# A change to a kernel

A Trainium2 kernel in raw Bass. Each change is traced through the code before it is run; then its result is given, and at the end why.

## The inputs

The reference program's inputs, by name, type and shape:

~~~text
x: float32 [64, 128, 128]
ctx_768: float32 [64, 77, 96]
mask_1x1xSxS2_bk0: bool [1, 1, 128, 77]
L0_xattn_ln_gamma: float32 [128]
L0_xattn_ln_beta: float32 [128]
L0_xattn_Wq: float32 [128, 1024]
L0_xattn_Wkv: float32 [96, 2048]
L0_xattn_Wo: float32 [1024, 128]
L0_xattn_bo: float32 [128]
L0_ffn_ln_gamma: float32 [128]
L0_ffn_ln_beta: float32 [128]
L0_ffn_fc1_q: int32 [128, 512]
L0_ffn_fc1_scales: float32 [1, 512]
L0_ffn_fc1_bias: float32 [512]
L0_ffn_fc2_q: int32 [512, 128]
L0_ffn_fc2_scales: float32 [4, 128]
L0_ffn_fc2_bias: float32 [128]
L1_xattn_Wq: float32 [128, 512]
L1_xattn_Wk: float32 [96, 512]
L1_xattn_Wv: float32 [96, 512]
L1_xattn_Wo: float32 [512, 128]
L1_xattn_bo: float32 [128]
L1_ffn_W1: float32 [512, 128]
L1_ffn_b1: float32 [512]
L1_ffn_W2: float32 [128, 512]
L1_ffn_b2: float32 [128]
L2_xattn_Wq: float32 [128, 1024]
L2_xattn_Wk: float32 [96, 1024]
L2_xattn_Wv: float32 [96, 1024]
L2_xattn_Wo: float32 [1024, 128]
L2_xattn_bo: float32 [128]
L2_ffn_gate_W: float32 [128, 8]
L2_ffn_W1: float32 [8, 128, 64]
L2_ffn_b1: float32 [8, 64]
L2_ffn_W2: float32 [8, 64, 128]
L2_ffn_b2: float32 [8, 128]
L2_ffn_Ws1: float32 [128, 64]
L2_ffn_bs1: float32 [64]
L2_ffn_Ws2: float32 [64, 128]
L2_ffn_bs2: float32 [128]
L2_ffn_route_scale: float32 []
L3_xattn_Wq: float32 [128, 128]
L3_xattn_bq: float32 [128]
L3_xattn_Wk: float32 [96, 128]
L3_xattn_bk: float32 [128]
L3_xattn_Wv: float32 [96, 128]
L3_xattn_bv: float32 [128]
L3_ffn_W1: float32 [8, 128, 512]
L3_ffn_b1: float32 [8, 512]
L3_ffn_W2: float32 [8, 512, 128]
L3_ffn_b2: float32 [8, 128]
L3_ffn_Wr: float32 [128, 8]
L3_ffn_br: float32 [8]
L3_ffn_gamma: float32 [128]
L3_ffn_beta: float32 [128]
~~~

## The kernel

This version passes the check below. Parts that the changes do not touch are left out, as marked.

~~~python
from contextlib import ExitStack
import numpy as np
import concourse.bass as bass
import concourse.mybir as mybir
F32 = mybir.dt.float32
F32R = mybir.dt.float32r
BF16 = mybir.dt.bfloat16
ALU = mybir.AluOpType
ACT = mybir.ActivationFunctionType
AX = mybir.AxisListType
ds = bass.ds
P = 128
# ... lines 13 to 16 left out
GT = 4
# ... lines 18 to 23 left out
    def __init__(self, sem, credit=0):
        self.sem, self.credit, self.base = sem, credit, credit
# ... lines 26 to 31 left out
        self.sem, self.base, self.credit, self.total = sem, base, credit, total
    def at(self, n):
        return n + self.base
    def free(self, n):
        return n + 1 + (self.base - self.credit)
def for_groups(eng, body, peel=1):
# ... lines 38 to 42 left out
def three_passes(eng, out, lhs, rhs, start=True, stop=True):
    eng.matmul(out, lhs[0], rhs[0], start=start, stop=False)
    eng.matmul(out, lhs[0], rhs[1], start=False, stop=False)
    return eng.matmul(out, lhs[1], rhs[0], start=False, stop=stop)
def bc(ap, n):
    return ap.unsqueeze(2).broadcast_to([ap.shape[0], ap.shape[1], n])
class Core:
    def __init__(self, nc, ctx, ins, out):
        self.nc, self.ctx, self.ins, self.out = nc, ctx, ins, out
# ... lines 52 to 68 left out
    def sb(self, ctx, name, shape, dt):
        return ctx.enter_context(self.nc.sbuf_tensor(name, shape, dt))
# ... lines 71 to 84 left out
        for who, sem, credit in self.credits:
            if who == owner:
                eng.sem_inc(sem, credit)
class Chain:
    def __init__(self, claim):
        self.claim, self.n = claim, 0
    def step(self, eng, ins):
        ins.then_inc(self.claim.sem, 1)
        self.n += 1
        eng.wait_ge(self.claim.sem, self.claim.at(self.n))
class LayerNorm:
    def __init__(self, core, twice=False, bias=None, dest=None, once=None):
        self.dest = dest or (lambda g, k: core.z[:, k, :])
        self.core, self.twice, self.bias = core, twice, bias
# ... lines 99 to 109 left out
        self.bias_added = core.claim("bias_added", GROUPS) if bias is not None else None
    def vector_stats(self, eng, g):
        c = self.core
        for k in range(GT):
            eng.bn_stats(c.stats[:, k, :], c.x[:, ds(GT * g + k, 1), :].rearrange("p a d -> p (a d)"))\
# ... lines 115 to 119 left out
    def pool(self, eng, g):
        c, n = self.core, 0
        def step(ins):
            nonlocal n
            ins.then_inc(self.rstd_step.sem, 1)
# ... lines 125 to 136 left out
    def pool_bias(self, eng, g):
        if self.bias is None:
# ... lines 139 to 141 left out
        xg = c.x[:, ds(GT * g, GT), :]
# ... lines 143 to 146 left out
        eng.tensor_tensor(xg, xg, self.bias[:, :].unsqueeze(1).broadcast_to([P, GT, P]), ALU.add)\
           .then_inc(self.bias_added.sem, 1)
    def vector_z(self, eng, g):
        c = self.core
        eng.wait_ge(self.rstd_step.sem, self.rstd_step.at(self.pool_steps * g + self.pool_steps))
        for k in range(GT):
            xk = c.x[:, ds(GT * g + k, 1), :].rearrange("p a d -> p (a d)")
# ... lines 154 to 166 left out
class BatchStats:
# ... lines 168 to 170 left out
        self.core = core
# ... lines 172 to 179 left out
    def mean_of(self, b):
        return self.mv[:, ds(b, 1), :].rearrange("p a s -> p (a s)")[:, 0:1]
    def rstd_of(self, b):
        return self.rstd[:, ds(b, 1)]
    def vector(self, eng):
        row = lambda t, b: t[:, ds(b, 1), :].rearrange("p a d -> p (a d)")
# ... lines 186 to 202 left out
    def scalar(self, eng):
        for q in range(self.PARTS):
            part = slice(self.TILES * q, self.TILES * (q + 1))
            eng.wait_ge(self.aggr_ready.sem, self.aggr_ready.at(self.TILES * (q + 1)))
            eng.activation(self.rstd[:, part], self.mv[:, part, 1], ACT.Sqrt, bias=self.core.eps[:, 0:1])\
               .then_inc(self.std_ready.sem, 1)
    def wait(self, eng, part=PARTS - 1):
        eng.wait_ge(self.rstd_ready.sem, self.rstd_ready.at(part + 1))
class SavedLayerNorm(LayerNorm):
    def __init__(self, core, batch, bias=None, dest=None):
        self.core, self.batch, self.bias, self.once = core, batch, bias, None
        self.dest = dest or (lambda g, k: core.z[:, k, :])
        self.z_ready = core.claim("z_ready", GT * GROUPS)
        self.bias_added = core.claim("bias_added", GROUPS) if bias is not None else None
    def vector_stats(self, eng, g):
        pass
    def pool(self, eng, g):
        pass
    def vector_z(self, eng, g):
        for k in range(GT):
            b = GT * g + k
            eng.tensor_scalar(self.dest(g, k), self.core.x[:, ds(b, 1), :].rearrange("p a d -> p (a d)"),
                              self.batch.mean_of(b), self.batch.rstd_of(b), ALU.subtract, ALU.mult)\
               .then_inc(self.z_ready.sem, 1)
# ... lines 227 to 237 left out
class Setup(Phase):
# ... lines 239 to 242 left out
        self.core = core
        ctx = core.ctx
        self.scope = ExitStack()
        core.ct_scope = ExitStack()
        ctx.callback(core.ct_scope.close)
        core.ct_hi = core.sb(core.ct_scope, "ct_hi", [CDIM, BATCH * KEYS], F32R)
        core.ct_lo = core.sb(core.ct_scope, "ct_lo", [CDIM, BATCH * KEYS], F32R)
# ... lines 250 to 260 left out
    def sync(self, eng):
        c = self.core
        for q in range(4):
            b = slice(16 * q, 16 * q + 16)
            eng.dma_start(self.rows[:, b, :], c.ins["ctx_768"][b].rearrange("b k c -> k b c"))\
               .then_inc(self.ctx_loaded.sem, 16)
    def load_x(self, eng):
        c = self.core
        for q in range(8):
            b = slice(8 * q, 8 * q + 8)
            eng.dma_start(c.x[:, b, :], c.ins["x"][b].rearrange("b t d -> t b d"))\
# ... lines 272 to 278 left out
        eng.affine_select(out=c.ident[:, :], in_=c.ident[:, :], compare_op=ALU.not_equal, fill=1.0,
                          base=0, pattern=[[-1, P]], channel_multiplier=1)\
# ... lines 281 to 316 left out
class CrossAttention(Phase):
    def __init__(self, core, name, heads, wq, wk, wv, wo, bo, before, twice=False,
                 gamma=None, beta=None, mask=None, setup=None):
        self.core, self.name, self.heads, self.before = core, name, heads, before
        self.setup = setup
        self.src = dict(wq=wq, wk=wk, wv=wv, wo=wo, bo=bo, gamma=gamma, beta=beta, mask=mask)
        self.masked, self.affine = mask is not None, gamma is not None
        H = heads
        self.rows = H * KEYS
        self.chunks = -(-self.rows // P)
        self.uses = -(-self.chunks // GT)
        self.banks = [6, 6, 4] if H == 16 else [4, 4]
        self.NB = len(self.banks)
        self.pairs = H // 2
        self.half = H // 2
        self.cyc = 2 * GT * self.uses + 1
        sb, ctx = core.sb, ExitStack()
        self.scope = ctx
        n = lambda s: f"{name}_{s}"
        self.mt_hi = sb(ctx, n("mt_hi"), [CDIM, H, P], F32R)
        self.mt_lo = sb(ctx, n("mt_lo"), [CDIM, H, P], F32R)
        self.vo_hi = sb(ctx, n("vo_hi"), [CDIM, H, P], F32R)
        self.vo_lo = sb(ctx, n("vo_lo"), [CDIM, H, P], F32R)
        self.bias = sb(ctx, n("bias"), [P, P], F32)
# ... lines 341 to 350 left out
        self.mx = sb(ctx, n("mx"), [P, H], F32)
        self.sm = sb(ctx, n("sm"), [P, H], F32)
        self.rs = sb(ctx, n("rs"), [P, H], F32)
        with ExitStack() as prep:
            self.wq = sb(prep, n("wq"), [P, H * HEAD], F32)
            self.wk = sb(prep, n("wk"), [CDIM, H * HEAD], F32)
            self.wv = sb(prep, n("wv"), [CDIM, H * HEAD], F32)
            self.wo = sb(prep, n("wo"), [P, self.pairs, P], F32)
            self.wt = sb(prep, n("wt"), [P, 2, P + 2 * CDIM], F32)
        self.keys = sb(ctx, n("keys"), [P, 2, GT, H, KEYS], F32)
        self.vals_t = sb(ctx, n("vals_t"), [P, 2, GT, H, KEYS], F32)
        ctx.close()
        T = BATCH
        cl = core.claim
# ... lines 365 to 373 left out
        self.ln = LayerNorm(core, twice, self.bias)
        self.proj_done = cl("proj_done", 2 * H * GROUPS)
        self.proj_copied = cl("proj_copied", 2 * H * GROUPS, credit=2, owner="scalar")
# ... lines 377 to 406 left out
    def sync(self, eng):
        s = self.src
        if not self.setup:
            eng.wait_ge(self.before.sem, self.before.at(1))
        sem = self.w_loaded.sem
# ... lines 412 to 414 left out
        with self.core.nc.allow_non_contiguous_dma("single columns"):
# ... lines 416 to 420 left out
            eng.dma_start(self.bias[:, :], s["bo"].partition_broadcast(P)).then_inc(self.bias_loaded.sem, 16)
        if self.setup:
            self.setup.load_x(eng)
# ... lines 424 to 434 left out
    def project(self, eng, g, k, j):
        c = self.core
        hi, lo = (self.vo_hi, self.vo_lo) if k >= 2 else (self.mt_hi, self.mt_lo)
        cols = ds(GCOLS * g, GCOLS)
# ... lines 439 to 457 left out
    def scores(self, eng, t, zt, keys, first=False):
# ... lines 459 to 476 left out
    def tensor(self, eng):
        c, H = self.core, self.heads
# ... lines 479 to 513 left out
        eng.wait_ge(self.proj_copied.sem, self.proj_copied.at(2 * H))
# ... lines 515 to 552 left out
    def copy_proj(self, eng, g, par, k, j, first=False):
# ... lines 554 to 560 left out
    def copy_zt(self, eng, par, u, slot):
        c = self.core
        eng.wait_ge(self.t_done.sem, self.t_done.at(u + 1))
        if self.affine:
            eng.activation(self.zt[:, par, :], c.ps_t[:, slot, :], ACT.Identity,
                           scale=self.gb[:, 0:1], bias=self.gb[:, 1:2]).then_inc(self.t_copied.sem, 1)
# ... lines 567 to 584 left out
    def scalar(self, eng):
        c, H = self.core, self.heads
# ... lines 587 to 611 left out
        def body(g, par, left):
            last = left == 0
            for k in range(GT):
# ... lines 615 to 617 left out
                if more and H == 8:
# ... lines 619 to 624 left out
                if more and H > 8:
# ... lines 626 to 638 left out
    def shift(self, eng, t, par):
# ... lines 640 to 642 left out
        for b in range(self.NB):
# ... lines 644 to 648 left out
            if self.masked:
                eng.tensor_tensor(dest, bank, self.mask_add[:, :].unsqueeze(1).broadcast_to([P, nh, KEYS]),
# ... lines 651 to 661 left out
    def normalise(self, eng, t, par):
        H = self.heads
        e = self.e[:, par, :].rearrange("p (h k) -> p h k", h=H)
# ... lines 665 to 675 left out
    def residual(self, eng, t, k):
        c = self.core
        eng.wait_ge(self.sum_done.sem, self.sum_done.at(t + 1))
        xt = c.x[:, ds(t, 1), :].rearrange("p a d -> p (a d)")
        eng.tensor_tensor(xt, c.ps_o[:, (k % 2) * P:(k % 2 + 1) * P], xt, ALU.add)\
           .then_inc(self.res_done.sem, 1)
    def vector(self, eng):
# ... lines 683 to 697 left out
        if not self.setup:
# ... lines 699 to 708 left out
        if self.setup:
            self.setup.wait_x(eng)
# ... lines 711 to 722 left out
                    eng.wait_ge(self.ln.bias_added.sem, self.ln.bias_added.at(g + 1))
                if not last and k == 1:
                    self.ln.vector_z(eng, g + 1)
                if more:
                    self.normalise(eng, t + 1, (k + 1) % 2)
                if not (last and k >= 2):
                    self.shift(eng, t + 2, k % 2)
                self.residual(eng, t, k)
                if left > 1 and k == GT - 1:
                    self.ln.vector_stats(eng, g + 2)
        for_groups(eng, body)
        eng.wait_ge(self.res_done.sem, self.res_done.at(BATCH))
        eng.sem_inc(self.done.sem, 1)
    def gpsimd(self, eng):
        eng.wait_ge(self.before.sem, self.before.at(1))
        self.ln.pool(eng, 0)
        eng.wait_ge(self.bias_loaded.sem, self.bias_loaded.at(16))
        self.ln.pool_bias(eng, 0)
        with eng.Fori(1, GROUPS) as g:
            self.ln.pool(eng, g)
# ... lines 743 to 751 stand in the diff
        G, C = GROUPS, self.C
        self.zt_turned = cl("zt_turned", G)
        self.zt_copied = cl("zt_copied", G)
        self.zt_hi_done = cl("zt_hi_done", G)
        self.zt_split = cl("zt_split", G)
        self.hid_done = cl("hid_done", C * G)
        self.act_done = cl("act_done", C * G)
        self.out_done = cl("out_done", G)
        self.added = cl("added", G, credit=2, owner="vector")
        self.done = cl("phase_done", 1)
    def buffers(self, ctx, n):
        sb = self.core.sb
        self.zt = sb(ctx, n + "zt", [P, GT * P], F32)
        self.zt_parts = [sb(ctx, f"{n}zt{h}", [P, 2, GT * P], F32R) for h in ("hi", "lo")]
        self.hid = sb(ctx, n + "hid", [P, 2, self.C, GT * P], F32)
    def hbank(self, c):
        return self.core.bank(c % self.RING)
    def obank(self, par):
        return self.core.bank(6 + par)
    def turn_z(self, eng, g, par):
        c = self.core
        eng.wait_ge(self.ln.z_ready.sem, self.ln.z_ready.at(GT * g + GT))
        for k in range(GT):
            mm = eng.transpose(c.bank(5)[:, k * P:(k + 1) * P], c.z[:, k, :], c.ident[:, :])
        mm.then_inc(self.zt_turned.sem, 1)
    def hidden(self, eng, g, par, first=False):
        eng.wait_ge(self.zt_split.sem, self.zt_split.at(g + 1))
        z = [p[:, par, :] for p in self.zt_parts]
        for c in range(self.C):
            if c >= self.RING:
                eng.wait_ge(self.act_done.sem, self.act_done.at(self.C * g + c - self.RING + 1))
            elif not first:
                older = max(j for j in range(self.C) if j % self.RING == c)
                eng.wait_ge(self.act_done.sem, self.act_done.at(self.C * (g - 1) + older + 1))
            w = self.widths[c]
            three_passes(eng, self.hbank(c)[0:w, :],
                         [q[:, c * P:c * P + w] for q in self.w1], z).then_inc(self.hid_done.sem, 1)
    def wait_hidden(self, eng, g):
        eng.wait_ge(self.act_done.sem, self.act_done.at(self.C * (g + 1)))
    def output(self, eng, g, par, tiles=range(GT)):
        if 0 in tiles:
            self.wait_hidden(eng, g)
            eng.wait_ge(self.added.sem, self.added.free(g))
# ... lines 795 to 805 stand in the diff
        pass
    def tensor_walk(self, eng):
        self.turn_z(eng, 0, 0)
        self.hidden(eng, 0, 0, True)
        self.turn_gates(eng, 0, 0, range(5))
        self.turn_z(eng, 1, 1)
        def step(g, par, left):
            if left > 0:
                self.hidden(eng, g + 1, 1 - par)
                self.turn_gates(eng, g + 1, 1 - par, (0, 1))
            if left > 1:
                self.turn_z(eng, g + 2, par)
            self.output(eng, g, par, (0, 1))
            if left > 0:
                self.turn_gates(eng, g + 1, 1 - par, (2, 3))
            self.output(eng, g, par, (2, 3))
            if left > 0:
                self.turn_gates(eng, g + 1, 1 - par, (4,))
        for_groups(eng, step)
    def copy_zt(self, eng, g, par, first=False):
        if not first:
# ... lines 827 to 829 left out
        if self.affine is not None:
            ins = eng.activation(self.zt[:, :], src, ACT.Identity, scale=self.affine[:, 0:1],
                                 bias=self.affine[:, 1:2])
        else:
            ins = eng.activation(self.zt[:, :], src, ACT.Copy)
        ins.then_inc(self.zt_copied.sem, 1)
    def activate(self, eng, g, par, first=False):
        eng.wait_ge(self.added.sem, self.added.free(g))
        for c in range(self.C):
            w = self.widths[c]
            eng.wait_ge(self.hid_done.sem, self.hid_done.at(self.C * g + c + 1))
            eng.activation(self.hid[0:w, par, c, :], self.hbank(c)[0:w, :], self.func,
                           bias=self.b1[0:w, c:c + 1]).then_inc(self.act_done.sem, 1)
# ... lines 843 to 861 left out
    def apply_gates(self, eng, g, par, which=range(5)):
        pass
    def add_output(self, eng, g, par):
# ... lines 865 to 868 left out
        xg = c.x[:, ds(GT * g, GT), :]
# ... lines 870 to 902 left out
class SiluFfn(Hidden):
    F = 512
    def __init__(self, core, before):
        self.core = core
        self.i = {k[len("L0_ffn_"):]: v for k, v in core.ins.items() if k.startswith("L0_ffn_")}
        C = self.F // P
        sb, ctx = core.sb, ExitStack()
        self.affine = sb(ctx, "f0_gb", [P, 2], F32)
        self.b1 = sb(ctx, "f0_b1", [P, C], F32)
        self.bias = sb(ctx, "f0_b2", [P, P], F32)
# ... lines 913 to 915 left out
        self.w2 = self.s2 = sb(ctx, "f0_w2", [P, C, P], F32)
        self.w1 = [sb(ctx, f"f0_w1{h}", [P, self.F], F32R) for h in ("hi", "lo")]
        self.once = sb(ctx, "f0_once", [P, GT, P], F32)
        self.setup(before, [P] * C, ACT.Silu, LayerNorm(core, True, self.bias, once=self.once))
# ... lines 920 to 923 left out
    def sync(self, eng):
        i = self.i
        eng.wait_ge(self.before.sem, self.before.at(1))
        with self.core.nc.allow_non_contiguous_dma("small columns"):
            for dst, src in (
# ... lines 929 to 935 left out
                    (self.bias[:, :], i["fc2_bias"].partition_broadcast(P))):
# ... lines 937 to 939 left out
    def vector(self, eng):
# ... lines 941 to 950 left out
        eng.tensor_scalar(self.bias[:, :], self.bias[:, :], 0.5, None, ALU.mult).then_inc(p.sem, 1)
# ... lines 952 to 965 left out
class QuantFfn(Phase):
    F = 512
    def __init__(self, core, before):
        self.core, self.before = core, before
        i = core.ins
        self.src = {k: i["L1_ffn_" + k] for k in ("W1", "b1", "W2", "b2")}
        self.C = C = self.F // P
        sb, ctx = core.sb, ExitStack()
# ... lines 974 to 978 left out
        self.bias = sb(ctx, n("b2"), [P, P], F32)
# ... lines 980 to 991 left out
        cl, G = core.claim, GROUPS
        self.loaded = cl("w_loaded", 16 * 4)
        self.ln = LayerNorm(core, False, self.bias,
                            lambda g, k: self.zall[:, ds(GT * g + k, 1), :].rearrange("p a d -> p (a d)"))
# ... lines 996 to 1012 left out
    def sync(self, eng):
        s, sem = self.src, self.loaded.sem
        eng.wait_ge(self.before.sem, self.before.at(1))
        with self.core.nc.allow_non_contiguous_dma("small columns"):
# ... lines 1017 to 1019 left out
            eng.dma_start(self.bias[:, :], s["b2"].partition_broadcast(P)).then_inc(sem, 16)
# ... lines 1021 to 1033 left out
    def scales(self, eng, n):
        mx, neg_mn = self.all[:, 1 + n, 0:1], self.all[:, 1 + n, 1:2]
        sc = lambda j: self.sc[:, n, j:j + 1]
        do = lambda ins: self.chain.step(eng, ins)
# ... lines 1038 to 1055 left out
    def ranges(self, eng, n, g, src):
        eng.tensor_reduce(self.rng[:, n, 0, ds(g, 1)], src, AX.X, ALU.max).then_inc(self.ranged.sem, 1)
        eng.tensor_reduce(self.rng[:, n, 1, ds(g, 1)], src, AX.X, ALU.min, negate=True)\
# ... lines 1059 to 1062 left out
    def vector(self, eng):
        c, C = self.core, self.C
        do = lambda ins: self.chain.step(eng, ins)
# ... lines 1066 to 1079 left out
        with eng.Fori(0, GROUPS - 1) as g:
# ... lines 1081 to 1083 left out
            self.ranges(eng, 0, g, self.zall[:, ds(GT * g, GT), :].rearrange("p k d -> p (k d)"))
# ... lines 1085 to 1091 left out
        def quantise_z(g, par):
            self.quantise(eng, 0, self.zall[:, ds(GT * g, GT), :].rearrange("p k d -> p (k d)"),
# ... lines 1094 to 1114 left out
        def step(g, par, left):
# ... lines 1116 to 1118 left out
            xg = c.x[:, ds(GT * g, GT), :].rearrange("p k d -> p (k d)")
# ... lines 1120 to 1124 left out
    def ranges_h(self, eng, g, par):
        h = self.h[:, par].rearrange("p c t -> p (c t)")
        eng.tensor_reduce(self.rng[:, 1, 0, ds(g, 1)], h, AX.X, ALU.max).then_inc(self.ranged.sem, 1)
        eng.tensor_reduce(self.rng[:, 1, 1, ds(g, 1)], h, AX.X, ALU.min, negate=True)\
           .then_inc(self.ranged.sem, 1)
    def tensor(self, eng):
        c, C = self.core, self.C
# ... lines 1132 to 1144 left out
        def hidden(g, n, first=False):
            for k in range(C):
                if not first:
                    eng.wait_ge(self.act_done.sem, self.act_done.at(C * (n - 1) + k + 1))
                eng.matmul(c.bank(k), self.wt[:, 0, k, :], self.zqt[:, ds(GT * P * g, GT * P)],
# ... lines 1150 to 1174 left out
    def scalar(self, eng):
        c, C = self.core, self.C
# ... lines 1177 to 1182 left out
        def copy_z(g, par):
            eng.wait_ge(self.zq_turned.sem, self.zq_turned.at(g + 1))
            eng.activation(self.zqt[:, ds(GT * P * g, GT * P)],
                           c.bank(5 + par)[:, 0:GT * P // 2].bitcast(BF16), ACT.Copy)\
               .then_inc(self.zqt_ready.sem, 1)
        def gelu(n, par):
            for k in range(C):
                eng.wait_ge(self.hid_done.sem, self.hid_done.at(C * n + k + 1))
                eng.activation(self.h[:, par, k, :], c.bank(k), ACT.Gelu, scale=self.sc[:, 0, 4:5],
                               bias=self.b1[:, k:k + 1]).then_inc(self.act_done.sem, 1)
# ... lines 1193 to 1211 left out
class TopTwo:
    def __init__(self, core, ctx, name, chain, parts=P, tiles=BATCH):
        sb, self.shape = core.sb, [parts, tiles, 8]
# ... lines 1215 to 1217 left out
        self.one = [sb(ctx, n(f"one{j}"), self.shape, F32) for j in range(2)]
# ... lines 1219 to 1222 left out
    def gpsimd(self, eng, ready):
        for e in range(8):
            ins = eng.memset(self.rank[:, e:e + 1], float(8 - e))
        ins.then_inc(ready.sem, 1)
    def vector(self, eng, score):
        do = lambda ins: self.chain.step(eng, ins)
        rank = self.rank[:, :].unsqueeze(1).broadcast_to(self.shape)
        tmp = self.tmp[:, :, :]
        for j in range(2):
            src = score if j == 0 else self.rest[:, :, :]
            do(eng.tensor_reduce(self.best[:, j, :], src, AX.X, ALU.max))
            do(eng.tensor_tensor(tmp, src, bc(self.best[:, j, :], 8), ALU.is_ge))
            do(eng.tensor_tensor(tmp, tmp, rank, ALU.mult))
            do(eng.tensor_reduce(self.first[:, j, :], tmp, AX.X, ALU.max))
            do(eng.tensor_tensor(self.one[j][:, :, :], rank, bc(self.first[:, j, :], 8), ALU.is_equal))
            if j == 0:
                do(eng.tensor_scalar(tmp, self.one[0][:, :, :], -1e30, None, ALU.mult))
                do(eng.tensor_tensor(self.rest[:, :, :], tmp, score, ALU.add))
class GatedFfn(Hidden):
    E = 8
    H = 64
    RING = 3
    def __init__(self, core, before):
        self.core = core
        i = {k[len("L2_ffn_"):]: v for k, v in core.ins.items() if k.startswith("L2_ffn_")}
        self.i = i
        sb, ctx = core.sb, ExitStack()
        n = lambda s: "f2_" + s
        self.C = 5
# ... lines 1252 to 1258 stand in the diff
        self.w2 = sb(ctx, n("w2"), [P, 5, P], F32)
        self.w1 = [sb(ctx, n("w1" + h), [P, 4 * P + self.H], F32R) for h in ("hi", "lo")]
        self.chain = Chain(core.claim("gate_step", 60))
# ... lines 1262 to 1279 stand in the diff
        self.logit_done = cl("logit_done", 1)
        self.exp_ready = cl("exp_ready", 1)
        self.w_ready = cl("wt_ready", 1)
        self.gates_ready = cl("gates_ready", 1)
        self.gate_staged = cl("gate_staged", G)
        self.gate_turned = cl("gate_turned", 5 * G)
        self.gate_taken = cl("gate_taken", 5 * G, credit=2, owner="vector")
    def staged_z(self, g, k):
        return self.hid[:, self.par, 0, k * P:(k + 1) * P]
    def sync(self, eng):
        i, sem = self.i, self.loaded.sem
        eng.wait_ge(self.before.sem, self.before.at(1))
        ld = lambda dst, src: eng.dma_start(dst, src).then_inc(sem, 16)
        with self.core.nc.allow_non_contiguous_dma("small columns"):
            ld(self.w1f[:, 0:4 * P].rearrange("d (e h) -> d e h", h=self.H), i["W1"].rearrange("e d h -> d e h"))
            ld(self.w1f[:, 4 * P:], i["Ws1"])
            for c in range(4):
                ld(self.w2[:, c, :], i["W2"][2 * c:2 * c + 2].rearrange("e h d -> (e h) d"))
            ld(self.w2[0:self.H, 4, :], i["Ws2"])
            for s in range(2):
                ld(self.b1[self.H * s:self.H * (s + 1), 0:4],
# ... lines 1301 to 1311 stand in the diff
            self.ln.pool_bias(eng, g)
# ... lines 1313 to 1320 stand in the diff
        eng.wait_ge(self.loaded.sem, self.loaded.at(16 * self.loads))
        def turn(g, par):
            eng.wait_ge(self.ln0.z_ready.sem, self.ln0.z_ready.at(GT * g + GT))
            eng.wait_ge(self.zs_copied.sem, self.zs_copied.free(g))
            for k in range(GT):
                mm = eng.transpose(c.ps_t[:, par, k * P:(k + 1) * P],
                                   self.hid[:, par, 0, k * P:(k + 1) * P], c.ident[:, :])
            mm.then_inc(self.zs_turned.sem, 1)
        turn(0, 0)
        def step(g, par, left):
            if left > 0:
                turn(g + 1, 1 - par)
            eng.wait_ge(self.zs_copied.sem, self.zs_copied.at(g + 1))
            for k in range(GT):
                mm = eng.matmul(c.ps_o[:, ds(self.E * GT * g + self.E * k, self.E)],
                                self.zs[:, par, k * P:(k + 1) * P], self.gw[:, :], start=True, stop=True)
            if left == 0:
                mm.then_inc(self.logit_done.sem, 1)
        for_groups(eng, step)
        eng.wait_ge(self.w_ready.sem, self.w_ready.at(1))
        eng.wait_ge(self.gates_ready.sem, self.gates_ready.at(1))
        self.tensor_walk(eng)
    def turn_gates(self, eng, g, par, which):
        c = self.core
        eng.wait_ge(self.gate_staged.sem, self.gate_staged.at(g + 1))
        for j in which:
            eng.wait_ge(self.gate_taken.sem, self.gate_taken.free(5 * g + j))
            o = c.bank(3 + (5 * par + j) % 2)
            for k in range(GT):
# ... lines 1350 to 1353 left out
                else:
                    mm = eng.transpose(o[0:self.E, k * P:(k + 1) * P], self.gate_g[:, par, k, :, 0],
                                       c.ident[:, :])
            mm.then_inc(self.gate_turned.sem, 1)
    def stage_gates(self, eng, g, par):
        eng.activation(self.gate_g[:, par].rearrange("p k e h -> p (k e) h"),
                       bc(self.gates[:, ds(GT * g, GT), :].rearrange("p k e -> p (k e)"), self.H),
                       ACT.Copy).then_inc(self.gate_staged.sem, 1)
    def scalar(self, eng):
        c = self.core
        eng.wait_ge(self.before.sem, self.before.at(1))
        eng.wait_ge(self.loaded.sem, self.loaded.at(16 * self.loads))
        self.batch.scalar(eng)
        def step(g, par, left):
            eng.wait_ge(self.zs_turned.sem, self.zs_turned.at(g + 1))
            eng.activation(self.zs[:, par], c.ps_t[:, par, :], ACT.Copy).then_inc(self.zs_copied.sem, 1)
        for_groups(eng, step)
        eng.wait_ge(self.logit_done.sem, self.logit_done.at(1))
        eng.activation(self.score[:, :, :].rearrange("p b e -> p (b e)"), c.ps_o[:, :], ACT.Exp, scale=-1.0)\
           .then_inc(self.exp_ready.sem, 1)
        eng.wait_ge(self.gates_ready.sem, self.gates_ready.at(1))
        self.stage_gates(eng, 0, 0)
        self.stage_gates(eng, 1, 1)
        self.scalar_walk(eng)
    def apply_gates(self, eng, g, par, which=range(5)):
        c = self.core
        for j in which:
            eng.wait_ge(self.gate_turned.sem, self.gate_turned.at(5 * g + j + 1))
            o = c.bank(3 + (5 * par + j) % 2)
            if j < 4:
                eng.wait_ge(self.act_done.sem, self.act_done.at(5 * g + j + 1))
# ... lines 1385 to 1391 stand in the diff
        do = lambda ins: self.chain.step(eng, ins)
        eng.wait_ge(self.before.sem, self.before.at(1))
        self.batch.vector(eng)
        def form(g, par, left):
            self.par = par
            eng.wait_ge(self.zs_turned.sem, self.zs_turned.at(g - 1))
            self.ln0.vector_z(eng, g)
        for_groups(eng, form)
        eng.wait_ge(self.loaded.sem, self.loaded.at(16 * self.loads))
        hi, lo = self.w1
        do(eng.tensor_copy(hi[:], self.w1f[:]))
        do(eng.tensor_tensor(lo[:], self.w1f[:], hi[:].bitcast(F32), ALU.subtract))
        eng.sem_inc(self.w_ready.sem, 1)
        sc = self.score[:, :, :]
        eng.wait_ge(self.exp_ready.sem, self.exp_ready.at(1))
        do(eng.tensor_scalar(sc, sc, 1.0, None, ALU.add))
        do(eng.reciprocal(sc, sc))
        do(eng.tensor_scalar(sc, sc, self.rs[:, 0:1], None, ALU.mult))
        eng.wait_ge(self.rank_ready.sem, self.rank_ready.at(1))
        self.top.vector(eng, sc)
        best, first = self.top.best, self.top.first
# ... lines 1413 to 1422 left out
class WideAttention(Phase):
    def __init__(self, core, before):
        self.core, self.before = core, before
        i = {k[len("L3_xattn_"):]: v for k, v in core.ins.items() if k.startswith("L3_xattn_")}
        self.i = i
        sb, ctx = core.sb, ExitStack()
# ... lines 1429 to 1436 left out
        self.bias = sb(ctx, n("bv"), [P, P], F32)
# ... lines 1438 to 1446 left out
        cl, G = core.claim, GROUPS
        self.loaded = cl("w_loaded", 16 * 6)
        self.ln = LayerNorm(core, False, self.bias)
# ... lines 1450 to 1464 left out
    def sync(self, eng):
        i, sem = self.i, self.loaded.sem
        eng.wait_ge(self.before.sem, self.before.at(1))
        with self.core.nc.allow_non_contiguous_dma("small columns"):
            for dst, src in ((self.wq, i["Wq"]), (self.wk, i["Wk"]), (self.wv, i["Wv"]),
                             (self.bq, i["bq"].unsqueeze(1)), (self.bk, i["bk"].unsqueeze(1)),
                             (self.bias, i["bv"].partition_broadcast(P))):
# ... lines 1472 to 1478 left out
    def tensor(self, eng):
# ... lines 1480 to 1482 left out
        def prepare(g, par, first=False):
            cols = ds(GCOLS * g, GCOLS)
# ... lines 1485 to 1501 left out
        def scores(g, par, first=False):
# ... lines 1503 to 1529 left out
    def scalar(self, eng):
# ... lines 1531 to 1533 left out
        def prepare(g, par):
            for n in range(5):
                eng.wait_ge(self.made.sem, self.made.at(5 * g + n + 1))
                dst, src, bias = ((self.zt[:, par], c.bank(0), None),
# ... lines 1538 to 1541 left out
                if bias is None:
                    ins = eng.activation(dst, src, ACT.Copy)
                else:
                    ins = eng.activation(dst, src, ACT.Identity, bias=bias[:, 0:1])
                ins.then_inc(self.copied.sem, 1)
# ... lines 1547 to 1576 left out
    def vector(self, eng):
        c = self.core
        do = lambda ins: self.chain.step(eng, ins)
# ... lines 1580 to 1591 left out
        def step(g, par, left):
# ... lines 1593 to 1599 left out
            eng.wait_ge(self.ln.bias_added.sem, self.ln.bias_added.at(g + 1))
            xg = c.x[:, ds(GT * g, GT), :].rearrange("p k d -> p (k d)")
            eng.tensor_tensor(xg, c.bank(7), xg, ALU.add).then_inc(self.added.sem, 1)
            if left > 0:
                self.softmax_back(eng, g + 1, 1 - par)
        for_groups(eng, step)
        eng.wait_ge(self.added.sem, self.added.at(GROUPS))
        eng.sem_inc(self.done.sem, 1)
class RoutedFfn(Phase):
    E = 8
    F = 512
    U = 2 * GT
    AHEAD = 3
    HIDDEN_BANKS = (0, 1, 4, 5)
    def __init__(self, core, before):
        self.core, self.before = core, before
        self.i = {k[len("L3_ffn_"):]: v for k, v in core.ins.items() if k.startswith("L3_ffn_")}
        core.ct_scope.close()
        sb, ctx, E, F = core.sb, ExitStack(), self.E, self.F
        n = lambda s: "f3_" + s
        self.C = C = F // P
# ... lines 1621 to 1627 stand in the diff
        self.beta = sb(ctx, n("beta"), [P, P], F32)
        self.ones = sb(ctx, n("ones"), [P, P], F32)
        self.batch = BatchStats(core, ctx, n("x"))
        self.mr = sb(ctx, n("mean_rstd"), [P, BATCH], F32)
        self.zmean = sb(ctx, n("zmean"), [P, BATCH], F32)
# ... lines 1633 to 1639 stand in the diff
        self.z = sb(ctx, n("z"), [P, 2, GT, P], F32)
        self.y = sb(ctx, n("y"), [P, 2, GT, P], F32)
        self.chain = Chain(core.claim("route_step", 60))
        with ExitStack() as early:
            self.wf = sb(early, n("wf"), [P, E * F], F32)
            self.top = TopTwo(core, early, n("top"), self.chain, BATCH, 1)
            self.score = sb(early, n("score"), [BATCH, 1, E], F32)
            self.choice = sb(early, n("choice"), [BATCH, 4], F32)
        self.zt = sb(ctx, n("zt"), [P, GT * P], F32)
        self.ztp = [sb(ctx, n("zt" + h), [P, 2, GT * P], F32R) for h in ("hi", "lo")]
        self.h = sb(ctx, n("h"), [P, 4, F], F32)
        self.ht = sb(ctx, n("ht"), [P, 2, F], F32)
# ... lines 1652 to 1657 stand in the diff
        self.w1_high = cl("act_step", 1)
        self.biased = cl("biased", NU)
        self.mr_ready = cl("mr_ready", 1)
        self.means_done = cl("t_done", 1)
        self.choice_ready = cl("choice_ready", 1)
        self.choice_done = cl("choice_done", 1)
        self.zmean_ready = cl("wt_ready", 1)
        self.logit_done = cl("logit_done", 1)
        self.exp_go = cl("shifted", 2)
        self.exp_ready = cl("exp_ready", 2)
        self.routed = cl("gates_ready", 1)
        self.zb_ready = cl("zb_ready", GT * G)
        self.zt_turned = cl("zt_turned", G)
        self.zt_copied = cl("zt_copied", G)
        self.zt_hi_done = cl("zt_hi_done", G)
        self.zt_split = cl("zt_split", G)
        self.hid_done = cl("hid_done", NU)
        self.act_done = cl("act_done", NU)
        self.h_turned = cl("gate_turned", NU)
        self.h_copied = cl("h_copied", NU)
        self.bg_ready = cl("gate_staged", G)
        self.out_done = cl("out_done", G)
        self.y_ready = cl("added", G, credit=2, owner="vector")
        self.y_stats = cl("y_stats", GT * G)
        self.y_seen = cl("stats_seen", G)
        self.y_aggr = cl("y_aggr", GT * G)
        self.y_rstd = cl("y_rstd", 2 * G)
        self.y_normed = cl("y_norm", GT * G)
        self.pool_seen = cl("pool_seen", G)
        self.stored = cl("stored", 16 * 8)
        self.y_pool = cl("y_pool", 3 * G, credit=2, owner="gpsimd")
        self.done = cl("phase_done", 1)
    def sync(self, eng):
        self.load(eng)
        c = self.core
        for q in range(8):
            eng.wait_ge(self.y_pool.sem, self.y_pool.at(3 * (2 * q + 2)))
            b = slice(8 * q, 8 * q + 8)
            eng.dma_start(c.out[b].rearrange("b t d -> t b d"), c.x[:, b, :]).then_inc(self.stored.sem, 16)
        eng.wait_ge(self.stored.sem, self.stored.at(16 * 8))
    def load(self, eng):
        i, sem = self.i, self.loaded.sem
# ... lines 1700 to 1706 stand in the diff
        ld(self.beta[:, :], i["beta"].partition_broadcast(P))
        eng.dma_start(self.b1[:, :], i["b1"].rearrange("e f -> (e f)").partition_broadcast(P))\
           .then_inc(self.late_loaded.sem, 16)
        eng.dma_start(self.w2[:, :].rearrange("p (a d) -> p a d", d=P),
                      i["W2"].rearrange("e (c p) d -> p (e c) d", p=P)).then_inc(self.w2_loaded.sem, 16)
# ... lines 1712 to 1717 stand in the diff
            eng.tensor_tensor(c.ln_var[:, :], self.mv[:, :, 1], c.eps[:, :], ALU.add)\
               .then_inc(self.y_rstd.sem, 1)
            eng.wait_ge(self.y_rstd.sem, self.y_rstd.at(2 * g + 1))
            eng.tensor_tensor(self.yr[:, par], c.ln_var[:, :], c.neg_half[:, :], ALU.pow)\
               .then_inc(self.y_rstd.sem, 1)
            y = self.y[:, par]
            row = lambda a: a[:, :].unsqueeze(1).broadcast_to([P, GT, P])
            eng.wait_ge(self.y_normed.sem, self.y_normed.at(GT * g + GT))
            eng.tensor_tensor(y, y, row(self.gamma), ALU.mult).then_inc(self.y_pool.sem, 1)
            eng.wait_ge(self.y_pool.sem, self.y_pool.at(3 * g + 1))
            eng.tensor_tensor(y, y, row(self.beta), ALU.add).then_inc(self.y_pool.sem, 1)
            eng.wait_ge(self.y_pool.sem, self.y_pool.at(3 * g + 2))
            eng.sem_inc(self.pool_seen.sem, 1)
            xg = c.x[:, ds(GT * g, GT), :]
            eng.tensor_tensor(xg, xg, y, ALU.add).then_inc(self.y_pool.sem, 1)
        for_groups(eng, lambda g, par, left: finish(g, par))
        eng.wait_ge(self.y_pool.sem, self.y_pool.at(3 * GROUPS))
        eng.sem_inc(self.done.sem, 1)
    def tensor(self, eng):
        c, C, F, U, A = self.core, self.C, self.F, self.U, self.AHEAD
# ... lines 1738 to 1744 left out
        for b in range(BATCH):
            if b % self.batch.TILES == 0:
                self.batch.wait(eng, b // self.batch.TILES)
            eng.matmul(c.bank(5)[:, b:b + 1], c.x[:, b, :], self.batch.rstd[:, b:b + 1], start=True, stop=True)
# ... lines 1749 to 1753 left out
        eng.matmul(c.bank(4)[0:BATCH, 0:self.E], self.zmean[:, :], self.wr[:, :], start=True, stop=True)\
           .then_inc(self.logit_done.sem, 1)
        eng.wait_ge(self.choice_ready.sem, self.choice_ready.at(1))
        one = c.ident[0:BATCH, 0:BATCH]
        for n in range(4):
            eng.matmul(c.bank(3)[:, n * BATCH:(n + 1) * BATCH],
                       self.choice[:, n:n + 1].broadcast_to([BATCH, P]), one, start=True, stop=True)
        eng.transpose(c.bank(4)[0:self.E, 0:BATCH], self.top.tmp[:, 0, :], one)\
           .then_inc(self.choice_done.sem, 1)
        def hidden(u, j, par):
            off = eng.value_load(self.offset[0:1].rearrange("p b s -> p (b s)")[:, ds(u, 1)],
                                 min_val=0, max_val=F * (self.E - 1))
            k = j // 2
            o = c.bank(self.HIDDEN_BANKS[j % 4])
            three_passes(eng, o, [q[:, par, k * P:(k + 1) * P] for q in self.ztp],
                         [q[:, ds(off, F)] for q in self.w1]).then_inc(self.hid_done.sem, 1)
        def turn(u, j):
            eng.wait_ge(self.act_done.sem, self.act_done.at(u + 1))
            for k in range(C):
                mm = eng.transpose(c.bank(2 + j % 2)[:, k * P:(k + 1) * P],
                                   self.h[:, j % 4, k * P:(k + 1) * P], c.ident[:, :])
            mm.then_inc(self.h_turned.sem, 1)
        def output(u, j, g, par):
            k, s = j // 2, j % 2
            off = eng.value_load(self.offset[0:1].rearrange("p b s -> p (b s)")[:, ds(u, 1)],
                                 min_val=0, max_val=F * (self.E - 1))
            o = c.bank(6 + par)[:, k * P:(k + 1) * P]
# ... lines 1781 to 1787 stand in the diff
                mm = eng.matmul(o, self.ht[:, s, q * P:(q + 1) * P], self.w2[:, ds(off + q * P, P)],
                                start=False, stop=(s == 1 and q == C - 1))
            if j == U - 1:
                mm.then_inc(self.out_done.sem, 1)
        eng.wait_ge(self.routed.sem, self.routed.at(1))
        eng.wait_ge(self.w2_loaded.sem, self.w2_loaded.at(16))
        eng.wait_ge(self.zt_split.sem, self.zt_split.at(1))
        for u in range(self.AHEAD):
            hidden(u, u, 0)
        turn(0, 0)
        def step(g, par, left):
            for j in range(U):
                u = U * g + j
                if j < U - A:
                    hidden(u + A, j + A, par)
                elif left > 0:
                    if j == U - A:
                        eng.wait_ge(self.zt_split.sem, self.zt_split.at(g + 2))
                    hidden(u + A, j + A - U, 1 - par)
                if j < U - 1 or left > 0:
# ... lines 1808 to 1812 left out
    def scalar(self, eng):
        c, U, A = self.core, self.U, self.AHEAD
        eng.wait_ge(self.before.sem, self.before.at(1))
        self.batch.scalar(eng)
# ... lines 1817 to 1828 left out
        def gelu(u, j):
            eng.wait_ge(self.biased.sem, self.biased.at(u + 1))
            h = self.h[:, j % 4, :]
            eng.activation(h, h, ACT.Gelu).then_inc(self.act_done.sem, 1)
        def scaled(u, j):
            w = self.weight[:, :, :].rearrange("p b s -> p (b s)")[:, ds(u, 1)]
# ... lines 1835 to 1844 left out
                if j < U - 1 or left > 0:
                    scaled(u + 1, j + 1)
                if j < U - A or left > 0:
                    gelu(u + A, j + A)
                if j == 2 and left > 0:
                    copy_zt(g + 1, 1 - par)
        for_groups(eng, step)
    def vector(self, eng):
        c, U, E, F, A = self.core, self.U, self.E, self.F, self.AHEAD
        do = lambda ins: self.chain.step(eng, ins)
        eng.wait_ge(self.before.sem, self.before.at(1))
        do(eng.memset(self.ones[:, :], 1.0))
        self.batch.vector(eng)
        eng.tensor_tensor(self.mr[:, :], self.batch.mv[:, :, 0], self.batch.rstd[:, :], ALU.mult)\
           .then_inc(self.mr_ready.sem, 1)
        eng.wait_ge(self.w1_high.sem, self.w1_high.at(1))
        do(eng.tensor_tensor(self.w1[1][:, :], self.wf[:, :], self.w1[0][:, :].bitcast(F32), ALU.subtract))
        def make_z(g, par, tiles=range(GT)):
            for k in tiles:
                col = ds(GT * g + k, 1)
                eng.tensor_scalar(self.z[:, par, k, :], c.x[:, col, :].rearrange("p a d -> p (a d)"),
# ... lines 1866 to 1872 stand in the diff
            eng.tensor_copy(self.ztp[0][:, par], self.zt[:, :]).then_inc(self.zt_hi_done.sem, 1)
        def split_low(g, par):
            eng.wait_ge(self.zt_hi_done.sem, self.zt_hi_done.at(g + 1))
            eng.tensor_tensor(self.ztp[1][:, par], self.zt[:, :], self.ztp[0][:, par].bitcast(F32),
                              ALU.subtract).then_inc(self.zt_split.sem, 1)
        make_z(0, 0)
        split_high(0, 0)
        split_low(0, 0)
        eng.wait_ge(self.means_done.sem, self.means_done.at(1))
        do(eng.tensor_scalar(self.zmean[:, :], c.bank(5)[:, 0:BATCH], 1.0 / P, None, ALU.mult))
        eng.scalar_tensor_tensor(out=self.zmean[:, :], in0=c.bank(3)[:, 0:BATCH], scalar=-1.0 / P,
                                 in1=self.zmean[:, :], op0=ALU.mult, op1=ALU.add)\
           .then_inc(self.zmean_ready.sem, 1)
        sc, tmp = self.score[:, 0, :], self.top.tmp[:, 0, :]
        red = self.top.first[:, 0, 0:1]
        eng.wait_ge(self.logit_done.sem, self.logit_done.at(1))
        do(eng.tensor_tensor(sc, c.bank(4)[0:BATCH, 0:E], self.br[0:BATCH, :], ALU.add))
        do(eng.tensor_reduce(red, sc, AX.X, ALU.max))
        do(eng.tensor_scalar(sc, sc, red, None, ALU.subtract))
        eng.sem_inc(self.exp_go.sem, 1)
        eng.wait_ge(self.exp_ready.sem, self.exp_ready.at(1))
# ... lines 1894 to 1899 left out
        one = [o[:, 0, :] for o in self.top.one]
# ... lines 1901 to 1903 left out
        do(eng.tensor_scalar(self.choice[:, 2:4], first, -float(F), float(E * F), ALU.mult, ALU.add))
# ... lines 1905 to 1916 left out
        do(eng.tensor_copy(self.by_expert[:, :], c.bank(4)[0:E, 0:BATCH]))
        eng.sem_inc(self.routed.sem, 1)
        def add_b1(u, j):
            off = eng.value_load(self.offset[0:1].rearrange("p b s -> p (b s)")[:, ds(u, 1)],
                                 min_val=0, max_val=F * (self.E - 1))
            eng.wait_ge(self.hid_done.sem, self.hid_done.at(u + 1))
            eng.tensor_tensor(self.h[:, j % 4, :], c.bank(self.HIDDEN_BANKS[j % 4]), self.b1[:, ds(off, F)], ALU.add)\
               .then_inc(self.biased.sem, 1)
        def y_sum(g, par, first=False):
# ... lines 1926 to 1950 left out
        def step(g, par, left, first=False, second=False):
# ... lines 1952 to 1984 left out
def cross_attention_ffn_kernel(nc, ins, out):
    with ExitStack() as ctx:
        core = Core(nc, ctx, ins, out)
# ... lines 1988 to 2012 left out
def build_phases(core):
    i = core.ins
    setup = Setup(core)
    phases, last = [setup], setup.done
# ... lines 2017 to 2021 left out
    add(CrossAttention, "a0", 16, i["L0_xattn_Wq"], wkv[:, 0:1024], wkv[:, 1024:2048],
        i["L0_xattn_Wo"], i["L0_xattn_bo"], twice=True,
        gamma=i["L0_xattn_ln_gamma"], beta=i["L0_xattn_ln_beta"],
        mask=i["mask_1x1xSxS2_bk0"].rearrange("a b q k -> (a b q) k"), setup=setup)
# ... lines 2026 to 2064 left out
~~~

## The check

Each version is built for the chip and then run in the instruction-level simulator with its race detector on. The run must end, and the outputs must be finite and agree with the reference within bounds. A version can fail by a data race, a semaphore race, a deadlock, NaN or inf, wrong values, a read of memory that it has not written, or a refusal by the build. The simulator fills memory that was never written with NaN and refuses most reads of bytes that still belong to an earlier tile.

## Change 1, to the kernel above

~~~diff
--- before.py
+++ after.py
@@ -743,9 +743,9 @@
             self.ln.pool_bias(eng, g)
 class Hidden(Phase):
     RING = 4
-    def setup(self, before, widths, func, ln, gated=False):
+    def setup(self, before, widths, func, ln):
         core = self.core
-        self.before, self.widths, self.func, self.gated = before, widths, func, gated
+        self.before, self.widths, self.func = before, widths, func
         self.C = len(widths)
         cl = core.claim
         self.ln = ln
@@ -795,11 +795,8 @@
         for k in tiles:
             o = self.obank(par)[:, k * P:(k + 1) * P]
             for c in range(self.C):
-                w = self.widths[c]
-                mm = eng.matmul(o, self.hid[0:w, par, c, k * P:(k + 1) * P], self.w2[0:w, c, :],
-                                start=c == 0, stop=c == self.C - 1 and not self.gated)
-            if self.gated:
-                mm = self.gated_bias(eng, g, par, k, o)
+                mm = eng.matmul(o, self.hid[:, par, c, k * P:(k + 1) * P], self.w2[:, c, :],
+                                start=c == 0, stop=c == self.C - 1)
         if GT - 1 in tiles:
             mm.then_inc(self.out_done.sem, 1)
     def turn_gates(self, eng, g, par, which):
@@ -1252,7 +1249,6 @@
         self.affine = None
         self.b1 = sb(ctx, n("b1"), [P, 5], F32)
         self.bias = sb(ctx, n("bs2"), [P, P], F32)
-        self.b2 = sb(ctx, n("b2"), [self.E, P], F32)
         self.gw = sb(ctx, n("gate_w"), [P, self.E], F32)
         self.rs = sb(ctx, n("route_scale"), [P, 1], F32)
         self.w1f = sb(ctx, n("w1"), [P, 4 * P + self.H], F32)
@@ -1262,18 +1258,17 @@
         self.top = TopTwo(core, ctx, n("top"), self.chain)
         self.score = sb(ctx, n("score"), [P, BATCH, self.E], F32)
         self.gates = sb(ctx, n("gates"), [P, BATCH, self.E], F32)
-        self.gate_t = sb(ctx, n("gate_t"), [self.E, 2, GT * P], F32)
         self.gate_g = sb(ctx, n("gate_g"), [P, 2, GT, self.E, self.H], F32)
         self.zs = sb(ctx, n("zs"), [P, 2, GT * P], F32)
         self.batch = BatchStats(core, ctx, n("x"))
         self.ln0 = SavedLayerNorm(core, self.batch, None, self.staged_z)
-        self.setup(before, [P] * 4 + [self.H], ACT.Gelu, gated=True,
-                   ln=SavedLayerNorm(core, self.batch, self.bias))
+        self.setup(before, [P] * 4 + [self.H], ACT.Gelu, ln=SavedLayerNorm(core, self.batch, self.bias))
         self.buffers(ctx, n(""))
         ctx.close()
         cl, G = core.claim, GROUPS
         self.loads = 14
         self.loaded = cl("w_loaded", 16 * self.loads)
+        self.rows_clear = cl("rows_clear", 2)
         self.rank_ready = cl("rank_ready", 1)
         self.zs_turned = cl("t_done", G)
         self.zs_copied = cl("t_copied", G, credit=2, owner="scalar")
@@ -1301,11 +1296,15 @@
                    i["b1"].rearrange("(c s) h -> s h c", s=2)[s])
             ld(self.b1[0:self.H, 4:5], i["bs1"].unsqueeze(1))
             ld(self.bias[:, :], i["bs2"].partition_broadcast(P))
-            ld(self.b2[:, :], i["b2"])
+            eng.wait_ge(self.rows_clear.sem, self.rows_clear.at(2))
+            ld(self.w2[self.H:self.H + self.E, 4, :], i["b2"])
             ld(self.gw[:, :], i["gate_W"])
             ld(self.rs[:, :], i["route_scale"].partition_broadcast(P))
     def gpsimd(self, eng):
         eng.wait_ge(self.before.sem, self.before.at(1))
+        eng.memset(self.w2[self.H:P, 4, :], 0.0).then_inc(self.rows_clear.sem, 1)
+        eng.memset(self.hid[self.H:P, :, 4, :], 0.0).then_inc(self.rows_clear.sem, 1)
+        eng.wait_ge(self.rows_clear.sem, self.rows_clear.at(2))
         self.top.gpsimd(eng, self.rank_ready)
         eng.wait_ge(self.loaded.sem, self.loaded.at(16 * self.loads))
         with eng.Fori(0, GROUPS) as g:
@@ -1313,8 +1312,6 @@
     def wait_hidden(self, eng, g):
         super().wait_hidden(eng, g)
         eng.wait_ge(self.gate_taken.sem, self.gate_taken.at(5 * g + 5))
-    def gated_bias(self, eng, g, par, k, o):
-        return eng.matmul(o, self.gate_t[:, par, k * P:(k + 1) * P], self.b2[:, :], start=False, stop=True)
     def tensor(self, eng):
         c = self.core
         eng.wait_ge(self.before.sem, self.before.at(1))
@@ -1385,7 +1382,7 @@
                 h = self.hid[:, par, j, :]
                 ins = eng.tensor_tensor(h, o, h, ALU.mult)
             else:
-                ins = eng.tensor_copy(self.gate_t[:, par], o[0:self.E, :])
+                ins = eng.tensor_copy(self.hid[self.H:self.H + self.E, par, 4, :], o[0:self.E, :])
             ins.then_inc(self.gate_taken.sem, 1)
     def vector(self, eng):
         c = self.core
@@ -1621,7 +1618,7 @@
         self.w1 = [sb(ctx, n("w1" + h), [P, E * F], F32R) for h in ("hi", "lo")]
         self.w2 = sb(ctx, n("w2"), [P, E * C * P], F32)
         self.b1 = sb(ctx, n("b1"), [P, E * F], F32)
-        self.b2 = sb(ctx, n("b2"), [E, P], F32)
+        self.b2 = sb(ctx, n("b2"), [P, P], F32)
         self.wr = sb(ctx, n("wr"), [P, E], F32)
         self.br = sb(ctx, n("br"), [P, E], F32)
         self.gamma = sb(ctx, n("gamma"), [P, P], F32)
@@ -1633,7 +1630,7 @@
         self.weight = sb(ctx, n("weight"), [P, BATCH, 2], F32)
         self.offset = sb(ctx, n("offset"), [P, BATCH, 2], mybir.dt.int32)
         self.by_expert = sb(ctx, n("by_expert"), [E, BATCH], F32)
-        self.by_expert_g = sb(ctx, n("by_expert_g"), [E, 2, GT], F32)
+        self.by_expert_g = sb(ctx, n("by_expert_g"), [P, 2, GT], F32)
         self.st = sb(ctx, n("y_stats"), [P, GT, 6], F32)
         self.mv = sb(ctx, n("y_mean_var"), [P, GT, 2], F32)
         self.yr = sb(ctx, n("y_rstd"), [P, 2, GT], F32)
@@ -1652,6 +1649,7 @@
         ctx.close()
         cl, G, NU = core.claim, GROUPS, 2 * BATCH
         self.loaded = cl("w_loaded", 16 * 6)
+        self.rows_clear = cl("rows_clear", 2)
         self.late_loaded = cl("late_loaded", 16)
         self.w2_loaded = cl("w2_loaded", 16)
         self.const_done = cl("rank_ready", 1)
@@ -1700,7 +1698,8 @@
         eng.wait_ge(self.before.sem, self.before.at(1))
         ld = lambda dst, src: eng.dma_start(dst, src).then_inc(sem, 16)
         ld(self.wf[:, :].rearrange("d (e f) -> d e f", e=self.E), i["W1"].rearrange("e d f -> d e f"))
-        ld(self.b2[:, :], i["b2"])
+        eng.wait_ge(self.rows_clear.sem, self.rows_clear.at(2))
+        ld(self.b2[0:self.E, :], i["b2"])
         ld(self.wr[:, :], i["Wr"])
         ld(self.br[:, :], i["br"].partition_broadcast(P))
         ld(self.gamma[:, :], i["gamma"].partition_broadcast(P))
@@ -1712,6 +1711,8 @@
     def gpsimd(self, eng):
         c = self.core
         eng.wait_ge(self.before.sem, self.before.at(1))
+        eng.memset(self.b2[:, :], 0.0).then_inc(self.rows_clear.sem, 1)
+        eng.memset(self.by_expert_g[:, :, :], 0.0).then_inc(self.rows_clear.sem, 1)
         self.top.gpsimd(eng, self.const_done)
         def finish(g, par):
             eng.wait_ge(self.y_aggr.sem, self.y_aggr.at(GT * g + GT))
@@ -1781,7 +1782,7 @@
             if j == 0:
                 eng.wait_ge(self.bg_ready.sem, self.bg_ready.at(g + 1))
             if s == 0:
-                eng.matmul(o, self.by_expert_g[:, par, k:k + 1].broadcast_to([self.E, P]), self.b2[:, :],
+                eng.matmul(o, self.by_expert_g[:, par, k:k + 1].broadcast_to([P, P]), self.b2[:, :],
                            start=True, stop=False)
             eng.wait_ge(self.h_copied.sem, self.h_copied.at(u + 1))
             for q in range(C):
@@ -1866,7 +1867,7 @@
                                   self.batch.mean_of(GT * g + k), self.batch.rstd_of(GT * g + k), ALU.subtract, ALU.mult)\
                    .then_inc(self.zb_ready.sem, 1)
         def stage_experts(g, par):
-            eng.tensor_copy(self.by_expert_g[:, par], self.by_expert[:, ds(GT * g, GT)])\
+            eng.tensor_copy(self.by_expert_g[0:E, par], self.by_expert[:, ds(GT * g, GT)])\
                .then_inc(self.bg_ready.sem, 1)
         def split_high(g, par):
             eng.wait_ge(self.zt_copied.sem, self.zt_copied.at(g + 1))
~~~

### Trace

1. Hunks in order.
- `Hidden.setup` loses `gated`.
- `Hidden.output` drops the `0:w` slices and the `gated_bias` matmul; the last chunk sets `stop`.
- `GatedFfn` drops `b2` and `gate_t`, calls `setup` without `gated`, and claims `rows_clear` with total 2.
- Its `sync` waits on `rows_clear`, then loads `b2` into `w2[64:72, 4, :]`.
- Its `gpsimd` clears `w2[64:128, 4, :]` and `hid[64:128, :, 4, :]`, then waits for 2. `gated_bias` goes.
- `apply_gates` writes tile 4 to `hid[64:72, par, 4, :]`.
- `RoutedFfn` widens `b2` and `by_expert_g` to 128 partitions, claims `rows_clear`, clears both tensors, loads `b2[0:8]` after a wait, contracts over 128 rows, and writes `by_expert_g[0:8, par]`.

2. Callers and names. `SiluFfn` passes `before, [P] * C, ACT.Silu, LayerNorm(...)`, four positional arguments that match the new signature. `GatedFfn` passes `ln=` by keyword. No printed line still reads `self.gated`, `gate_t` or `GatedFfn.b2`. For `SiluFfn` every width is 128, so `hid[:, ...]` and `w2[:, c, :]` name the same rows as before.

3. Does chunk 4 of `GatedFfn.output` read an unwritten row? In `w2[:, 4, :]`, rows 0 to 63 come from the `Ws2` load, rows 64 to 127 from the memset, and rows 64 to 71 are then overwritten by `b2`. In `hid[:, par, 4, :]`, rows 0 to 63 come from `activate` (w = 64), rows 64 to 71 from `apply_gates`, and rows 72 to 127 from the memset, whose slice `:` covers both parities. `staged_z` touches chunk 0 only. All 128 rows have a writer, and the extra 56 products are 0 times 0. The eight gate rows meet the eight rows of `b2`, which is the sum that the removed matmul added.

4. Load order in `GatedFfn`. The memset and the `b2` DMA share bytes. `sync` issues the DMA after `wait_ge(rows_clear, at(2))`, and each memset carries one increment, so the value 2 needs both complete. The `Ws2` DMA can run beside the memset, but it writes partitions 0 to 63 and the memset 64 to 127. The count of loads is 2 for `w1f`, 4 for `w2`, 1 for `Ws2`, 2 for `b1`, then `bs1`, `bs2`, `b2`, `gate_W` and `route_scale`: 14. That matches `self.loads = 14`. TensorE waits for 16 * 14 before its walk. `gpsimd` needs only `before` to reach the memsets, so the new wait on `sync` closes no cycle.

5. First write of gates against the memset of `hid`. `gpsimd` waits for 2 before `self.top.gpsimd(eng, self.rank_ready)`. `vector` waits `rank_ready.at(1)` before the top-two work, and the gates depend on that work. The first copy into `hid[64:72, 0, 4, :]` is therefore after the memset. TensorE is covered through `gate_taken`.

6. Reuse of the gate rows. Can the copy for group g overwrite rows still read by `output(g - 2)`? Group 0 takes its tile 4 in the prologue, with parity 0. Group 1 is turned after `output(0, ..., (2, 3))` and writes parity 1. Group 2's tile 4 is turned after `output(1)`, and parity 0 was last read by `output(0)`, earlier on TensorE. The Trainium skill's TensorE page states that matmuls start and complete in program order, so `gate_turned` at 5 * 2 + 5 = 15 implies that `output(0)` has ended. A middle group g and the last have the same distance of one whole group.

7. Read side: `output` with tile 0 calls `wait_hidden`, which still waits `act_done` at 5(g+1) and `gate_taken` at 5g + 5. For g = 0 these are 5 and 5. The base value aside, all four products and the copy are in before any matmul reads. The removed `gated_bias` carried no wait of its own.

8. ScalarE's chunk 4 and VectorE's gate copy may now run together in the same free-dimension bytes of `hid`. They write partitions 0 to 63 and 64 to 71, which are disjoint. Nothing needs to order the pair.

9. Operands. The copy reads PSUM partitions 0 to 7 and writes SBUF from partition 64, with one input only, so the rule on two SBUF inputs in different quadrants does not arise. Shapes are [8, 512] on both sides. The memsets run on GpSimd into SBUF, starting at partition 64 or 0. The matmul is fp32 with K = 128 and output 128 by 128 in one bank, closed by `stop=c == self.C - 1`.

10. `RoutedFfn` ordering. `b2` is cleared whole, `sync` waits for both increments, then loads rows 0 to 7. The loads are `wf`, `b2`, `wr`, `br`, `gamma` and `beta`: 6, as `16 * 6` says. `gpsimd` here has no wait after its memsets. Is `stage_experts` ordered after the clear of `by_expert_g`? The memset increment is needed by `sync` before it loads `wr`. The logit matmul reads `wr`, `logit_done` follows it, and `vector` waits `logit_done` before it forms the choices and copies `by_expert`. What orders TensorE after `loaded` is left out, but that matmul needs it already. The const memsets behind `const_done` also follow on the same queue.

11. `by_expert_g[:, par, k:k+1].broadcast_to([P, P])` has a [128, 1] source; rows 8 to 127 stay zero in both parities since the copy touches `0:E`. `bg_ready` still gates j == 0. The slot reuse between `stage_experts` calls keeps its schedule, whose call sites are left out. Both tensors lie in `ctx`, not in `early`, so `wf` and `top` do not cover them.

12. Space and the shared name. A tile on fewer partitions already reserves its bytes on all 128, so `RoutedFfn` grows by nothing; `GatedFfn` gives back 512 + 4096 bytes per partition. `rows_clear` is claimed twice with 2 each; `claim` is left out, but `at(n)` adds `base`, as for `w_loaded`. The second pair of increments follows `before`, which follows every Gated load and thus the first waits. One extra hardware semaphore is used, and the total of names cannot be formed.

13. Weighing: no fault is met. The riskiest new access is the full-height read of `hid[:, par, 4, ...]`, closed by the `hid[self.H:P, :, 4, :]` memset together with the `gate_taken.at(5 * g + 5)` wait. What remains open is the unseen `claim`. The forecast is that the version passes.

Verdict before the run: it passes the check (chance of passing: 88 in 100).

### Result

The version passed the check. It also gave the right result on a Trainium2 chip.

## Why change 1 passed

A near version failed with a data race:

~~~text
RaceCondition: Serialization hazard (Pool instruction with Q7 core 0 writing SBUF partitions 64-79 then Pool instruction with Q7 core 4 writing SBUF partitions 64-79): the earlier instruction is Pool instruction #434 and engine Pool is only synchronized with Pool instructions through #432 when the current instruction issues; two Q7 cores both reading, or both writing, the same 16 SBUF partitions at the same time can corrupt data and hang the Pool engine (seen on trn2 hardware). Make the Pool engine wait for the earlier instruction's completion before it issues the current one.
Earlier instruction:
[cut]
~~~

From that version to this one:

~~~diff
--- before.py
+++ after.py
@@ -1305,4 +1305,5 @@
         eng.memset(self.w2[self.H:P, 4, :], 0.0).then_inc(self.rows_clear.sem, 1)
         eng.memset(self.hid[self.H:P, :, 4, :], 0.0).then_inc(self.rows_clear.sem, 1)
+        eng.wait_ge(self.rows_clear.sem, self.rows_clear.at(2))
         self.top.gpsimd(eng, self.rank_ready)
         eng.wait_ge(self.loaded.sem, self.loaded.at(16 * self.loads))
~~~

The easy place to break was the Pool queue in `GatedFfn.gpsimd`. Both new memsets start at partition 64 (`self.w2[self.H:P, 4, :]`, `self.hid[self.H:P, :, 4, :]`). The Q7 cores are counted from the operand's start, so core 0 writes partitions 64-79. The next Pool instructions are the `self.rank` memsets in `TopTwo.gpsimd`. Their allocation is left out, but `parts=P` suggests that they start at 0 and cover 128 partitions, which gives 64-79 to core 4.

The tensors differ, so no byte is shared. The message's rule asks less: two cores both writing the same 16 partitions at once can corrupt data and hang Pool. The Trainium skill's GPSIMD page supplies the other half: consecutive Pool instructions are not a barrier between cores.

`eng.wait_ge(self.rows_clear.sem, self.rows_clear.at(2))` holds Pool until both memsets complete. The near version lacks only that line. Its run reports core 0, then core 4, on 64-79, with Pool synchronized through #432 while #434 is outstanding. #434 is likely the `hid` memset and the later instruction likely the first `rank` memset.

The two new memsets share start 64, hence one core map. In `RoutedFfn` the new memsets start at 0, and the `rank` memsets after them likely do too, so the maps agree without a wait.

The trace in hindsight. The forecast was right, but its reasons miss the riskiest place. Step 5 quotes the deciding wait before `self.top.gpsimd`, yet uses it only to order the memset of `hid` before VectorE's copy. Step 9 notes memsets "starting at partition 64 or 0" and does not ask which core serves 64-79 in each. Step 13 ranks the full-height read of `hid` as riskiest; that access is indeed closed, by writers on all 128 rows.

The recounts hold: 14 loads, 6 loads, 56 zero rows, 15 for `gate_turned`, and 512 + 4096 bytes.

Steps 10 and 11 rested on a left-out order after `loaded` and unseen `stage_experts` call sites, and step 12 on the unseen `claim`. The pass settles these for the simulator's check, and the chip run gave the right result.

To carry over. When a Pool instruction with a nonzero start partition is added, compare its core-to-partition map with its neighbours on the Pool queue, even where they touch different tensors. If two cores would write the same 16 partitions, look for a wait on the earlier one's completion before the later one issues.
